# A change to a kernel

A Trainium2 kernel in raw Bass. Each change is traced through the code before it is run; then its result is given, and at the end why.

## The inputs

The reference program's inputs, by name, type and shape:

~~~text
x: float32 [32, 32, 256]
cond_2048: float32 [32, 256]
L0_cond_W_ih: float32 [256, 768]
L0_cond_W_hh: float32 [256, 768]
L0_cond_b_ih: float32 [768]
L0_cond_b_hh: float32 [768]
L0_attn_Wq: float32 [2048, 256]
L0_attn_Wk: float32 [2048, 256]
L0_attn_Wv: float32 [2048, 256]
L0_attn_Wo: float32 [256, 2048]
L0_attn_bo: float32 [256]
L0_cond2_b: float32 [256]
L0_ffn_router_w: float32 [8, 256]
L0_ffn_w1: float32 [8, 256, 128]
L0_ffn_w2: float32 [8, 256, 128]
L0_ffn_w3: float32 [8, 128, 256]
~~~

## The kernel

This version passes the check below. Parts that the changes do not touch are left out, as marked.

~~~python
from contextlib import ExitStack
import concourse.bass as bass
from concourse import mybir
F32 = mybir.dt.float32
F16 = mybir.dt.float16
U32 = mybir.dt.uint32
ALU = mybir.AluOpType
ACT = mybir.ActivationFunctionType
AX = mybir.AxisListType
P = 128
BATCH, STEPS, DIM = 32, 32, 256
TOKENS = BATCH * STEPS
KC = DIM // P
HEADS, HEAD_DIM = 32, 64
HALF = HEAD_DIM // 2
PER_GROUP = P // HALF
GROUPS = HEADS // PER_GROUP
CB = 4
CW = DIM // CB
TILE_B = P // STEPS
PAIR = 2 * STEPS
TILES = TOKENS // P
BH = BATCH // 2
TH = TOKENS // 2
# ... lines 25 to 28 left out
CH_GROUPS = DIM // CB
# ... lines 30 to 34 left out
HALF_FIRST = ((0, 0), (0, 1), (1, 0), (1, 1))
# ... lines 36 to 38 left out
X2_LAST = 4 * (GROUPS - 1)
# ... lines 40 to 61 left out
SPLIT_COLS = SPLIT_STEP * SPLITS
# ... lines 63 to 71 left out
def block_kernel(nc: bass.Bass, x_t, h0, w_ih, w_hh, gate_bias, w_first, w_qk, w_v, w_o, bo, tables, w_conv, conv_b, out):
    ctx = ExitStack()
    with ctx:
# ... lines 75 to 78 left out
        def sem(name):
            return ctx.enter_context(nc.semaphore(name))
# ... lines 81 to 83 left out
        xT = sb("xT", [P, KC, STEPS + 2, BATCH])
        x2 = sb("x2", [P, KC, BATCH, STEPS])
        hs_hi = sb("hs_hi", [P, KC, BATCH, STEPS], F16)
        hs_lo = sb("hs_lo", [P, KC, BATCH, STEPS], F16)
        w_gru = sb("w_gru", [P, 2, 3, KC, CB, CW])
# ... lines 89 to 91 left out
        bias16 = sb("bias16", [P, 4 * CW], F16)
        bias_s = sb("bias_s", [P, 4 * CW])
        ones16 = sb("ones16", [P, P], F16)
        warm = sb("warm", [P, 512], F16)
# ... lines 96 to 101 left out
        arena = sb("arena", [P, SPLIT_COLS])
        w_hi = sb("w_hi", [P, SPLIT_COLS], F16)
        w_lo = sb("w_lo", [P, SPLIT_COLS], F16)
        split_by = sb("split_by", [P, 1])
        raw_qk = sb("raw_qk", [P, QK_COLS])
        raw_v = sb("raw_v", [P, V_COLS])
        raw_o = sb("raw_o", [P, WO_COLS])
        tab = sb("tab", [P, TAB_COLS])
        bo_s = sb("bo_s", [P, KC])
        conv_bs = sb("conv_bs", [P, KC])
        k_bd = sb("k_bd", [P, HP, BATCH, 2, STEPS])
        conv_bd = sb("conv_bd", [P, CH_GROUPS, CB, STEPS, 2], F16)
        v_s = sb("v_s", [P, TILES, VW])
        soft = sb("soft", [P, 2, TILES_H * PER_GROUP, STEPS])
        stats = sb("stats", [P, 2, 3, TILES_H * PER_GROUP])
        turned = sb("turned", [P, 2, TILES_H * PER_GROUP, STEPS])
        p_bd = sb("p_bd", [P, 2, TILES_H * PER_GROUP, PAIR])
        o_hi = sb("o_hi", [P, HP, TOKENS], F16)
        o_lo = sb("o_lo", [P, HP, TOKENS], F16)
# ... lines 121 to 137 stand in the diff
        at = 3 * qk_cols
        gate_f = arena[:, at:at + 2 * QT].rearrange("p (u c) -> p u c", u=2)
        hid_f = arena[:, at + 2 * QT:at + 4 * QT].rearrange("p (u c) -> p u c", u=2)
        xc_hi = hs_hi[:, :, :, :].rearrange("p m a b -> p m (a b)")
        xc_lo = hs_lo[:, :, :, :].rearrange("p m a b -> p m (a b)")
        y_hi, y_lo = o_hi, o_lo
        hid_hi, hid_lo = (k_bd[:, n, :, :, :].rearrange("p b e t -> p (b e t)").bitcast(F16)[:, 0:2 * QT]
                          .rearrange("p (u c) -> p u c", u=2) for n in range(2))
        logits = sb("logits", [P, TILES, EXPERTS])
        top = sb("top", [P, TILES, 8])
        top_at = sb("top_at", [P, TILES, 8], U32)
        top_f = sb("top_f", [P, TILES, 8])
        route = sb("route", [P, TILES, 4])
        pick = sb("pick", [P, TILES, 3, EXPERTS])
        rot = [tab[:, n * STEPS:(n + 1) * STEPS] for n in range(ROT)]
        mask = tab[:, TAB_MASK:TAB_MASK + STEPS]
        ident = tab[:, TAB_IDENT:TAB_IDENT + P]
        iota = tab[:, TAB_IOTA:TAB_IOTA + EXPERTS]
        def qk_w(w, at, pair, k):
# ... lines 157 to 176 left out
        def attended_in(g, half):
            return ps_s if isinstance(g, int) and (g, half) == (GROUPS - 1, 1) else ps_o
        def attended_part(g, half, pair):
            return attended_in(g, half)[:, pair, :].rearrange("p (h n q) -> p h n q", h=HP, q=PAIR)
        def part_o(o, half, pair):
            return o[:, :, half * TH:(half + 1) * TH].rearrange("p h (n a q) -> p h n a q", a=2, q=PAIR)[:, :, :, pair, :]
# ... lines 183 to 213 left out
        reset_ready = sem("reset_ready")
        update_ready = sem("update_ready")
        reset_done = sem("reset_done")
        cand_summed = sem("cand_summed")
        cand_ready = sem("cand_ready")
        kept_ready = sem("kept_ready")
        kept_turned = sem("kept_turned")
        fresh_ready = sem("fresh_ready")
        fresh_turned = sem("fresh_turned")
        state_new = sem("state_new")
        state_ready = sem("state_ready")
        hs_hi_saved = sem("hs_hi_saved")
        hs_saved = sem("hs_saved")
        last_headed = sem("last_headed")
        last_split = sem("last_split")
        w_scaled = sem("w_scaled")
        w_headed = sem("w_headed")
        w_split = sem("w_split")
        x2_updated = sem("x2_updated")
# ... lines 233 to 239 stand in the diff
        v_w_ready = sem("v_w_ready")
        o_w_ready = sem("o_w_ready")
        v_projected = sem("v_projected")
        v_ready = sem("v_ready")
        scored = sem("scored")
        masked = sem("masked")
        max_ready = sem("max_ready")
        shifted = sem("shifted")
        exp_ready = sem("exp_ready")
        sum_ready = sem("sum_ready")
        rsum_ready = sem("rsum_ready")
        prob_ready = sem("prob_ready")
        prob_turned = sem("prob_turned")
        prob_spread = sem("prob_spread")
        attended = sem("attended")
        o_headed = sem("o_headed")
        o_split = sem("o_split")
        o_projected = sem("o_projected")
        conv_loaded = sem("conv_loaded")
        conv_w_headed = sem("conv_w_headed")
        conv_w_split = sem("conv_w_split")
        conv_zeroed = sem("conv_zeroed")
        conv_spread = [sem(f"conv_spread{m}") for m in range(KC)]
# ... lines 263 to 291 left out
        def _(sp):
            sp.dma_start(bias_raw[:, :], gate_bias).then_inc(bias_loaded, 16)
            sp.dma_start(wih, w_ih).then_inc(wih_loaded, 16)
            sp.dma_start(whh[:, R], w_hh[:, R]).then_inc(whh_loaded[0], 16)
            sp.dma_start(whh[:, N:Z + 1], w_hh[:, N:Z + 1]).then_inc(whh_loaded[1], 16)
            sp.dma_start(xT[:, :, X_FIRST:STEPS, :], x_t[:, :, X_FIRST:STEPS, :]).then_inc(x_loaded, 16)
            sp.wait_ge(update_gates, 2)
            for part in range(2):
                cut = (A_SPLIT_2 - A_SPLIT) * SPLIT_STEP
                cols = slice(cut) if part == 0 else slice(cut, SPLIT_COLS)
                sp.dma_start(arena[:, cols], w_first[:, cols]).then_inc(first_loaded[part], 16)
            sp.dma_start(tab[:, :], tables).then_inc(consts_loaded, 16)
            sp.dma_start(conv_bs[:, :], conv_b).then_inc(consts_loaded, 16)
            sp.dma_start(bo_s[:, :], bo).then_inc(consts_loaded, 16)
            def load(raw, w, at, loaded):
                sp.dma_start(raw[:, :], w[bass.ds(at, 1)].rearrange("o p c -> p (o c)")).then_inc(loaded, 16)
            load(raw_qk, w_qk, 0, qk_loaded)
            load(raw_v, w_v, 0, v_loaded)
            load(raw_o, w_o, 0, o_loaded)
            def swap(j, half, pair):
                sp.wait_ge(qk_sines, j * 4 + (2 * half + pair + 1))
# ... lines 313 to 324 stand in the diff
                if more:
                    sp.wait_ge(qk_w_ready, 2 * g + 2)
                    load(raw_qk, w_qk, g + 1, qk_loaded)
                sp.wait_ge(v_w_ready, g + 1)
                load(raw_v, w_v, g + 1, v_loaded)
                sp.wait_ge(o_w_ready, g + 2)
                load(raw_o, w_o, g + 1, o_loaded)
                swap(g + 2, 0, 0)
                swap(g + 2, 0, 1)
# ... lines 334 to 339 stand in the diff
            swap(1, 0, 1)
            with sp.Fori(0, GROUPS - 3) as g:
                group(g, True)
            group(GROUPS - 3, False)
            swap(GROUPS - 1, 1, 0)
            swap(GROUPS - 1, 1, 1)
            sp.wait_ge(conv_zeroed, 1)
            sp.wait_ge(conv_w_split, 1)
# ... lines 348 to 353 stand in the diff
                sp.dma_start(out[bass.ds(n, 1)].rearrange("o q p c -> p (o q) c"), out_f[:, bass.ds(n * QTILES, QTILES), :])\
                    .then_inc(stored, 16)
            for q in range(QTILES):
                sp.wait_ge(tile_done, q + 1)
                sp.dma_start(out[QUARTERS - 1, q], out_f[:, (QUARTERS - 1) * QTILES + q, :]).then_inc(stored, 16)
            sp.wait_ge(stored, 16 * (QUARTERS - 1 + QTILES))
        @block.tensor
        def _(pe):
            def three(ps, a_hi, a_lo, b_hi, b_lo, first, last):
                pe.matmul(ps, a_lo, b_hi, start=first, stop=False)
                pe.matmul(ps, a_hi, b_lo, start=False, stop=False)
                return pe.matmul(ps, a_hi, b_hi, start=False, stop=last)
            def add_input(bank, cols, gate, u):
                for k in range(KC):
                    for c in range(CB):
                        mm = pe.matmul(bank[BATCH * c:BATCH * (c + 1), cols], x_now[:, u, k, :], wih[:, gate, k, c, :],
                                       start=False, stop=False, skip_group_check=True)
                return mm
            def add_state(bank, cols, rows, w, ks=range(KC), last=True):
                for k in ks:
                    for c in range(CB):
                        mm = pe.matmul(bank[BATCH * c:BATCH * (c + 1), cols], rows[:, k, :], w[:, k, c, :],
                                       start=False, stop=last and k == KC - 1, skip_group_check=True)
                return mm
            def gru_inputs(t, u):
                pe.wait_ge(x_ready, t + 1)
                pe.wait_ge(cand_seeded, t + 1)
                add_input(ps_o[:, u, :], slice(0, CW), N, u)
                pe.wait_ge(update_seeded, t + 1)
                add_input(bank_z(u), slice(0, CW), Z, u)
                pe.wait_ge(reset_seeded, t + 1)
                add_input(ps_s[:, 0, :], slice(0, CW), R, u).then_inc(x_projected, 1)
            def gru_state(t, u):
                half = whh_half.rearrange("p n (k c g) -> p n k c g", k=KC, c=CB)
                pe.wait_ge(kept_turned, t + 1)
                add_state(ps_s[:, 0, :], slice(0, CW), by_batch(keptT), half[:, 0], last=False)
                add_state(ps_o[:, u, :], slice(CW, 2 * CW), by_batch(keptT), half[:, 1], last=False)
                pe.wait_ge(fresh_turned, t + 1)
                add_state(ps_s[:, 0, :], slice(0, CW), by_batch(freshT), whh[:, R]).then_inc(reset_gates, 1)
                add_state(ps_o[:, u, :], slice(CW, 2 * CW), by_batch(freshT), whh[:, N]).then_inc(cand_gates, 1)
                pe.wait_ge(state_ready, t + 1)
                add_state(bank_z(u), slice(0, CW), stateT[:, 1 - u], whh[:, Z]).then_inc(update_gates, 1)
            def project_part(pair, part, steps):
                cols = slice(part * P, part * P + P)
# ... lines 398 to 410 left out
            pe.wait_ge(ones_ready, CB)
# ... lines 412 to 420 left out
            for part in range(2):
                project_part(0, part, slice(0, STEPS - 2))
            pe.wait_ge(hs_saved, STEPS + 1)
            pe.wait_ge(last_split, 1)
            for part in range(2):
                mm = project_part(0, part, slice(STEPS - 2, STEPS))
            mm.then_inc(qk_projected, 1)
            pe.wait_ge(fresh_ready, STEPS + 1)
            for part in range(2):
                mm = project_part(1, part, slice(0, STEPS))
            mm.then_inc(qk_projected, 1)
            def project_qk(j, half, pairs=range(2)):
                at = QK1_AT if isinstance(j, int) and j == 1 else QK_AT
                for pair in pairs:
                    if half == 0 and not isinstance(j, int):
                        pe.wait_ge(qk_w_ready, j * 2 + (pair - 3))
                        pe.wait_ge(x2_updated, j * 4 + (pair - 1))
                    if half == 1 or (isinstance(j, int) and j == 1):
                        pe.wait_ge(qk_products, j * 4 + (2 * half + pair - 1))
                    for part in range(2):
                        for k in range(KC):
                            cols = slice(part * P, part * P + P)
# ... lines 443 to 447 left out
            def project_v(j, pairs=range(TILES // 2)):
                for n in pairs:
                    if n >= 2:
                        pe.wait_ge(v_ready, j * 4 + (n - 1))
                    elif not (isinstance(j, int) and j == 0):
                        pe.wait_ge(o_split, j * 4 + (n - 1))
                    for h in range(2):
                        tile = 2 * n + h
                        seqs = slice(tile * TILE_B, (tile + 1) * TILE_B)
                        for k in range(KC):
                            mm = three(ps_o[:, n % 2, h * VW:(h + 1) * VW],
                                       hs_hi[:, k, seqs, :], hs_lo[:, k, seqs, :],
                                       v_w(w_hi, k), v_w(w_lo, k), k == 0, k == KC - 1)
                    mm.then_inc(v_projected, 1)
            def score(g, half):
                pe.wait_ge(k_spread, g * 2 + (half + 1))
                pe.wait_ge(qk_rotated, g * 4 + (2 * half + 2))
                for tile in range(TILES_H):
                    for hp in range(HP):
                        for b in range(TILE_B):
                            seq = half * BH + tile * TILE_B + b
# ... lines 469 to 473 left out
            def attend(g, half):
# ... lines 475 to 481 left out
                for hp in range(HP):
                    for tile in range(TILES_H):
                        for e in range(2):
                            head = 2 * hp + e
                            at = (hp * TILES_H + tile) * PAIR
                            for pair in range(2):
                                rows = slice(PAIR * pair, PAIR * (pair + 1))
                                mm = pe.matmul(attended_in(g, half)[HEAD_DIM * e:HEAD_DIM * (e + 1), pair, at:at + PAIR],
                                               v_s[rows, half * TILES_H + tile, head * HEAD_DIM:(head + 1) * HEAD_DIM],
                                               p_bd[rows, half, tile * PER_GROUP + head, :], start=True, stop=True,
                                               skip_group_check=True)
                mm.then_inc(attended, 2)
            def project_o(g, order):
                pe.wait_ge(o_w_ready, g + 1)
                into, more = isinstance(g, int) and g == GROUPS - 1, isinstance(g, int) and g == GROUPS - 2
                for half, m in order:
                    if m == 0:
                        pe.wait_ge(o_split, g * 4 + (2 * half + 2))
                    if half == 0 and not into:
                        pe.wait_ge(qk_products, g * 4 + (7 + m))
                    for hp in range(HP):
                        at = (WO_LAST_AT if into else WO_AT) + hp * DIM + m * P
                        mm = three(ps_qk[:, 2 * m + half, :], w_hi[:, at:at + P], w_lo[:, at:at + P],
                                   o_hi[:, hp, half * TH:(half + 1) * TH], o_lo[:, hp, half * TH:(half + 1) * TH],
                                   hp == 0 and not into, hp == HP - 1 and not more)
                    mm.then_inc(o_projected, 1)
            def group(g):
                attend(g, 1)
                score(g + 1, 0)
                project_o(g, HALF_FIRST)
                score(g + 1, 1)
                project_qk(g + 2, 0)
                pe.wait_ge(v_w_ready, g + 1)
                project_v(g + 1)
                project_qk(g + 2, 1, range(1))
                attend(g + 1, 0)
                project_qk(g + 2, 1, range(1, 2))
            def last_groups(g):
# ... lines 520 to 530 stand in the diff
            pe.wait_ge(w_split, -(-W1_AT // SPLIT_STEP))
            project_qk(0, 1)
# ... lines 533 to 541 stand in the diff
            pe.wait_ge(w_split, SPLITS)
            with pe.Fori(0, GROUPS - 2) as g:
                group(g)
            last_groups(GROUPS - 2)
            def turn_residual(m, tiles):
                for tile in tiles:
                    a, b = divmod(tile % TILES_H * DIM + m * P, 512)
                    mm = pe.matmul((ps_s, ps_o)[tile // TILES_H][:, a, b:b + P], x2[:, m, tile * TILE_B:(tile + 1) * TILE_B, :],
                                   ident, start=True, stop=True)
                return mm
            def convolve(m):
                pe.wait_ge(conv_spread[m], CB * 16)
                pe.wait_ge(x_split, 2 * (m + 1))
                for d in range(STEPS):
                    w = conv_bd[:, m * STEPS + d].rearrange("p c t n -> p (c t) n")
                    cols = slice(d * BATCH, (d + 1) * BATCH)
                    a, b = divmod(d * BATCH, 512)
                    mm = three(ps_qk[:, 2 * m + a, b:b + BATCH], w[:, :, 0], w[:, :, 1],
                               xc_hi[:, m, cols], xc_lo[:, m, cols], True, True)
# ... lines 561 to 581 left out
            pe.wait_ge(x2_updated, X2_LAST + 2)
            turn_residual(0, range(TILES))
            convolve(0)
            pe.wait_ge(x2_updated, X2_LAST + 4)
# ... lines 586 to 626 left out
        def _(act):
            act.dma_start(state[:, :], h0).then_inc(h0_loaded, 16)
            act.dma_start(xT[:, :, 0:X_FIRST, :], x_t[:, :, 0:X_FIRST, :]).then_inc(x_first_loaded, 16)
# ... lines 630 to 638 left out
            for u in range(2):
                nc.scalar.activation(x_now[:, u, :, :], xT[:, :, u, :], ACT.Copy, scale=STATE_SCALE).then_inc(x_ready, 1)
# ... lines 641 to 651 left out
            for n, (part, gate) in enumerate(((0, R), (1, N))):
                act.wait_ge(whh_loaded[part], 16)
                last = nc.scalar.activation(whh_half[:, n], whh[:, gate].rearrange("p k c g -> p (k c g)"), ACT.Copy, scale=0.5)
            last.then_inc(kept_turned, 1)
            act.wait_ge(hs_saved, 2)
            def gru_steps(i, split):
                for u in range(2):
# ... lines 659 to 670 left out
                    nc.scalar.activation(x_now[:, u, :, :], xT[:, :, bass.ds(t + 2, 1), :].rearrange("p k o b -> p k (o b)"),
                                         ACT.Copy, scale=STATE_SCALE).then_inc(x_ready, 1)
                    if split and u == 0:
                        cols = bass.ds((i - A_SPLIT) * SPLIT_STEP, SPLIT_STEP)
                        nc.scalar.activation(w_hi[:, cols], arena[:, cols], ACT.Copy, scale=SPLIT).then_inc(w_headed, 1)
                if split:
                    nc.scalar.activation(arena[:, cols], arena[:, cols], ACT.Copy, scale=SPLIT).then_inc(w_scaled, 1)
# ... lines 678 to 692 left out
            for m in range(KC):
                nc.scalar.activation(x2[:, m, :, :], xT[:, m, 0:STEPS, :].rearrange("p t b -> p b t"), ACT.Identity,
                                     bias=bo_s[:, m:m + 1]).then_inc(x2_updated, 2)
            def spread_k(j, half):
                act.wait_ge(qk_rotated, j * 4 + (2 * half + 1))
                for e in range(2):
                    rows = slice(HEAD_DIM * e, HEAD_DIM * (e + 1))
                    last = nc.scalar.copy(k_bd[rows, :, half * BH:(half + 1) * BH, e, :],
                                          k_s[rows, :, half * BH:(half + 1) * BH, :])
                last.then_inc(k_spread, 1)
# ... lines 703 to 722 left out
            def take_v(j, pairs=range(TILES // 2)):
                for n in pairs:
                    act.wait_ge(v_projected, j * 4 + (n + 1))
                    nc.scalar.copy(v_s[:, 2 * n:2 * n + 2, :], ps_o[:, n % 2, :]).then_inc(v_ready, 1)
            def spread_p(g, half, blocks=range(TILE_B)):
                act.wait_ge(prob_turned, g * 2 + (half + 1))
                for b in blocks:
                    part = slice(STEPS * b, STEPS * (b + 1))
                    last = nc.scalar.copy(p_bd[part, half, :, STEPS * (b % 2):STEPS * (b % 2 + 1)], turned[part, half, :, :])
                if b == TILE_B - 1:
                    last.then_inc(prob_spread, 1)
            def group(g):
# ... lines 735 to 745 left out
                spread_p(g + 1, 0)
                exponent(g + 1, 1)
                take_v(g + 1)
                spread_p(g + 1, 1)
            def last_groups(g):
                head_o(g, 0)
                head_o(g, 1)
                spread_k(g + 1, 0)
                head_o(g, 2)
                head_o(g, 3)
                spread_k(g + 1, 1)
                head_v(g)
                head_w_o(g, WO_LAST_AT)
                exponent(g + 1, 0)
                spread_p(g + 1, 0, range(1))
                take_v(g + 1, range(1))
                spread_p(g + 1, 0, range(1, 2))
                take_v(g + 1, range(1, 2))
                exponent(g + 1, 1)
                spread_p(g + 1, 0, range(2, TILE_B))
                take_v(g + 1, range(2, 4))
                spread_p(g + 1, 1)
                for n in range(4):
                    head_o(g + 1, n)
            act.wait_ge(k_diag_zeroed, 1)
# ... lines 771 to 781 stand in the diff
            last_groups(GROUPS - 2)
            nc.scalar.preload_act_table(ACT.Silu)
            def xc(part, m, half):
                return part[:, m, :].rearrange("p (c b) -> p c b", b=BATCH)[:, :, half * BH:(half + 1) * BH]
            for m in range(KC):
                for half in range(2):
                    act.wait_ge(x_turned, 2 * m + half + 1)
                    nc.scalar.copy(xc(xc_hi, m, half), x_turned_f[:, m, :, half * BH:(half + 1) * BH]).then_inc(x_headed, 1)
            def head_y(n):
                m, a, b = Y_PIECES[n]
                act.wait_ge(y_turned, n + 1)
                nc.scalar.activation(y_hi[:, m, a * STEPS:b * STEPS], y_turned_f[:, m, a:b, :].rearrange("p b t -> p (b t)"),
                                     ACT.Identity, bias=conv_bs[:, m:m + 1]).then_inc(y_headed, 1)
            def take_residual(half):
                act.wait_ge(residual_turned, half + 1)
                bank = (ps_s, ps_o)[half]
                nc.scalar.copy(out_f[:, half * TILES_H:(half + 1) * TILES_H, :].rearrange("p n c -> p (n c)"),
                               bank[:, :, :].rearrange("p a c -> p (a c)")).then_inc(residual_ready, 1)
            take_residual(0)
# ... lines 801 to 827 left out
        def _(dve):
# ... lines 829 to 831 left out
            for c in range(CB):
                rows = slice(BATCH * c, BATCH * (c + 1))
                nc.vector.memset(ones16[rows, rows], 1.0).then_inc(ones_ready, 1)
# ... lines 835 to 849 left out
            with dve.Fori(0, A_LOOPS) as i:
                for u in range(2):
# ... lines 852 to 856 left out
                        .then_inc(reset_done, 1)
                    dve.wait_ge(reset_done, t + 1)
                    nc.vector.scalar_tensor_tensor(cand[:, 0, :], cand[:, 0, :], 0.5, ps_o[:, u, 0:CW], ALU.mult, ALU.add)\
                        .then_inc(cand_summed, 1)
                    dve.wait_ge(state_new, t + 1)
                    dve.wait_ge(update_ready, t + 1)
                    nc.vector.scalar_tensor_tensor(kept, update(u), 1.0, state[:, :], ALU.add, ALU.mult).then_inc(kept_ready, 1)
                    dve.wait_ge(kept_ready, t + 1)
                    nc.vector.transpose(keptT, kept).then_inc(kept_turned, 1)
                    dve.wait_ge(cand_ready, t + 1)
                    nc.vector.scalar_tensor_tensor(fresh[:, :], update(u), 1.0, cand[:, 1, :], ALU.subtract, ALU.mult)\
                        .then_inc(fresh_ready, 1)
                    dve.wait_ge(fresh_ready, t + 2)
                    nc.vector.transpose(freshT, fresh[:, :]).then_inc(fresh_turned, 1)
                    nc.vector.scalar_tensor_tensor(state[:, :], kept, 0.5, fresh[:, :], ALU.mult, ALU.add).then_inc(state_new, 1)
                    dve.wait_ge(hs_saved, t + 1)
                    dve.wait_ge(state_new, t + 2)
                    nc.vector.transpose(stateT[:, u, :, :].rearrange("p e b -> p (e b)"), state[:, :]).then_inc(state_ready, 1)
                    seed_cand(u)
# ... lines 876 to 889 stand in the diff
            def wide(a, half):
                return stats[:, half, a, :].rearrange("p (r o) -> p r o", o=1).broadcast_to([P, rows, STEPS])
            def softmax_front(g, half):
                dve.wait_ge(scored, g * 2 + (half + 1))
                nc.vector.tensor_tensor(scores(half), scores(half), over(mask, rows), ALU.add).then_inc(masked, 1)
                dve.wait_ge(masked, g * 2 + (half + 1))
                nc.vector.tensor_reduce(stats[:, half, 0, :], scores(half), AX.X, ALU.max).then_inc(max_ready, 1)
                dve.wait_ge(max_ready, g * 2 + (half + 1))
                nc.vector.tensor_tensor(soft[:, half, :, :], scores(half), wide(0, half), ALU.subtract).then_inc(shifted, 1)
            def normalize(g, half):
                dve.wait_ge(exp_ready, g * 2 + (half + 1))
                nc.vector.tensor_reduce(stats[:, half, 1, :], scores(half), AX.X, ALU.add).then_inc(sum_ready, 1)
                dve.wait_ge(sum_ready, g * 2 + (half + 1))
                nc.vector.reciprocal(stats[:, half, 2, :], stats[:, half, 1, :]).then_inc(rsum_ready, 1)
                dve.wait_ge(rsum_ready, g * 2 + (half + 1))
                nc.vector.tensor_tensor(soft[:, half, :, :], scores(half), wide(2, half), ALU.mult)\
                    .then_inc(prob_ready, 1)
            def turn_probs(g, half):
                dve.wait_ge(prob_ready, g * 2 + (half + 1))
# ... lines 909 to 912 left out
            def tail_o(g, n):
                half, pair = n // 2, n % 2
                dve.wait_ge(o_headed, g * 4 + (n + 1))
                nc.vector.tensor_tensor(part_o(o_lo, half, pair), attended_part(g, half, pair), part_o(o_hi, half, pair), ALU.subtract)\
                    .then_inc(o_split, 1)
            def add_o(g, n, order):
# ... lines 919 to 921 left out
                nc.vector.scalar_tensor_tensor(part, ps_qk[:, 2 * m + half, :], 1.0 / (SPLIT * SPLIT * STATE_SCALE), part,
                                               ALU.mult, ALU.add).then_inc(x2_updated, 1)
            def group(g):
# ... lines 925 to 930 left out
                dve.wait_ge(x2_updated, g * 4 + 4)
                for n in range(4):
                    add_o(g, n, HALF_FIRST)
# ... lines 934 to 952 left out
            nc.vector.tensor_tensor(hs_lo[:, :, :, STEPS - 1], stateT[:, 1, :, :], hs_hi[:, :, :, STEPS - 1], ALU.subtract)\
# ... lines 954 to 966 left out
            with dve.Fori(0, GROUPS - 2) as g:
                group(g)
            last_groups(GROUPS - 2)
            def turn_x(m, half, updates):
                seqs = slice(half * BH, (half + 1) * BH)
                dve.wait_ge(x2_updated, X2_LAST + updates)
                nc.vector.transpose(x_turned_f[:, m, :, seqs].rearrange("p c b -> p b c"), x2[:, m, seqs, :]).then_inc(x_turned, 1)
            def tail_x(m, half):
                seqs = slice(half * BH, (half + 1) * BH)
                dve.wait_ge(x_headed, 2 * m + half + 1)
                nc.vector.tensor_tensor(xc_lo[:, m, :].rearrange("p (c b) -> p c b", b=BATCH)[:, :, seqs], x_turned_f[:, m, :, seqs],
                                        xc_hi[:, m, :].rearrange("p (c b) -> p c b", b=BATCH)[:, :, seqs], ALU.subtract)\
# ... lines 979 to 985 left out
            def tail_y(n):
                m, a, b = Y_PIECES[n]
                cols = slice(a * STEPS, b * STEPS)
                dve.wait_ge(y_headed, n + 1)
                nc.vector.scalar_tensor_tensor(y_lo[:, m, cols], y_turned_f[:, m, a:b, :].rearrange("p b t -> p (b t)"),
                                               conv_bs[:, m:m + 1], y_hi[:, m, cols], ALU.add, ALU.subtract).then_inc(y_split, 1)
            dve.wait_ge(x2_updated, X2_LAST)
            add_o(GROUPS - 1, 0, CHANNELS_FIRST)
            turn_x(0, 0, 1)
            add_o(GROUPS - 1, 1, CHANNELS_FIRST)
            turn_x(0, 1, 2)
            tail_x(0, 0)
            add_o(GROUPS - 1, 2, CHANNELS_FIRST)
            tail_x(0, 1)
            add_o(GROUPS - 1, 3, CHANNELS_FIRST)
# ... lines 1001 to 1014 left out
            def find_top():
# ... lines 1016 to 1021 left out
                nc.vector.tensor_tensor(route[:, :, 0:1], top[:, :, 0:1], top[:, :, 1:2], ALU.subtract)\
# ... lines 1023 to 1054 left out
            def tail_hidden(n, e):
                dve.wait_ge(hidden_headed, n * EXPERTS + (e + 1))
                nc.vector.tensor_tensor(hid_lo[:, e % 2, :], hid_f[:, e % 2, :], hid_hi[:, e % 2, :], ALU.subtract)\
                    .then_inc(hidden_split, 1)
            def combine(n, e, contracted_by, first, tiles=range(QTILES)):
# ... lines 1060 to 1063 left out
                for q in tiles:
                    tile = bass.ds(n * QTILES + q, 1)
                    row = out_f[:, tile, :].rearrange("p o c -> p (o c)")
                    last = nc.vector.scalar_tensor_tensor(row, sums(e)[:, q * DIM:(q + 1) * DIM],
                                                          pick[:, tile, 2, e:e + 1].rearrange("p o c -> p (o c)"), row,
                                                          ALU.mult, ALU.add)
                if QTILES - 1 in tiles:
                    last.then_inc(combined, 1)
# ... lines 1072 to 1099 left out
                    at = (n, e - 2) if e >= 2 else (n - 1, EXPERTS + e - 2)
                    combine(*at, n * EXPERTS + (e - 1), False, range(1))
                    tail_hidden(n, e)
                    combine(*at, n * EXPERTS + (e - 1), False, range(1, QTILES))
            first_quarter()
            with dve.Fori(1, QUARTERS) as n:
                quarter(n)
            combine(QUARTERS - 1, EXPERTS - 2, TOTAL - 1, False)
            dve.wait_ge(combined, TOTAL - 1)
            for q in range(QTILES):
                tile = (QUARTERS - 1) * QTILES + q
                dve.wait_ge(contracted, TOTAL + q)
                nc.vector.scalar_tensor_tensor(out_f[:, tile, :], last_sums(q),
                                               pick[:, tile, 2, EXPERTS - 1:EXPERTS], out_f[:, tile, :],
                                               ALU.mult, ALU.add).then_inc(tile_done, 1)
        @block.gpsimd
        def _(pool):
            nc.gpsimd.memset(split_by[:, :], SPLIT).then_inc(hs_saved, 2)
            nc.gpsimd.memset(xT[:, :, STEPS:STEPS + 2, :], 0.0).then_inc(o_w_ready, 1)
# ... lines 1119 to 1128 stand in the diff
                hi = hs_hi[:, :, :, now].rearrange("p k b o -> p k (b o)")
                lo = hs_lo[:, :, :, now].rearrange("p k b o -> p k (b o)")
                nc.gpsimd.tensor_copy(hi, stateT[:, u, :, :]).then_inc(hs_hi_saved, 1)
                pool.wait_ge(hs_hi_saved, t + 1)
                nc.gpsimd.tensor_tensor(lo, stateT[:, u, :, :], hi, ALU.subtract).then_inc(hs_saved, 1)
            with pool.Fori(0, A_SPLIT + 1) as i:
                for u in range(2):
                    split_state(i * 2 + u, u)
            with pool.Fori(A_SPLIT + 1, A_SPLIT_END + 1) as i:
                cols = bass.ds((i - (A_SPLIT + 1)) * SPLIT_STEP, SPLIT_STEP)
                split_state(i * 2, 0)
                split_state(i * 2 + 1, 1)
                pool.wait_ge(w_headed, i - A_SPLIT)
                pool.wait_ge(w_scaled, i - A_SPLIT)
                nc.gpsimd.tensor_tensor(w_lo[:, cols], arena[:, cols], w_hi[:, cols], ALU.subtract).then_inc(w_split, 1)
            split_state(STEPS - 2, 0)
# ... lines 1145 to 1153 stand in the diff
                nc.gpsimd.tensor_tensor(raw, raw, by, ALU.mult).then_inc(w_scaled, 1)
                pool.wait_ge(w_scaled, order)
                nc.gpsimd.tensor_tensor(tail, raw, head, ALU.subtract).then_inc(ready, 1)
            def split_qk(pair, order):
                by = split_by[:, 0:1].rearrange("p (k c) -> p k c", k=1).broadcast_to([P, KC, DIM])
                split_weights(qk_half(raw_qk, 0, pair), qk_half(w_hi, QK_AT, pair), qk_half(w_lo, QK_AT, pair), by, order, qk_w_ready)
            def split_all(raw, at, order, ready):
                cols = raw.shape[1]
                split_weights(raw[:, :], w_hi[:, at:at + cols], w_lo[:, at:at + cols], split_by[:, 0:1].broadcast_to([P, cols]),
# ... lines 1163 to 1173 stand in the diff
                split_qk(0, order + 1)
                add_products(g + 1, 1, 0)
                add_products(g + 1, 1, 1)
                split_qk(1, order + 2)
                split_all(raw_v, V_AT, order + 3, v_w_ready)
                split_all(raw_o, WO_AT, order + 4, o_w_ready)
                if last:
                    split_conv(0)
                add_products(g + 2, 0, 0)
            for half in range(2):
                for pair in range(2):
                    add_products(0, half, pair)
            pool.wait_ge(k_spread, 1)
            add_products(1, 0, 0)
            with pool.Fori(0, GROUPS - 3) as g:
                group(g, g * 4 + SPLITS)
            group(GROUPS - 3, 4 * (GROUPS - 3) + SPLITS, last=True)
# ... lines 1191 to 1198 stand in the diff
    angle = (np.arange(STEPS, dtype=np.float32)[None, :] * inv[:, None]).astype(np.float32)
    cos, sin = np.cos(angle).astype(np.float32), np.sin(angle).astype(np.float32)
    t = np.zeros((P, TAB_COLS), np.float32)
    for pair, scale in enumerate((1.0 / (SPLIT * STATE_SCALE), HEAD_DIM ** -0.5 / (SPLIT * STATE_SCALE))):
        for n, table in enumerate((np.concatenate([cos, cos]), np.concatenate([sin, -sin]))):
            at = (2 * pair + n) * STEPS
            t[:, at:at + STEPS] = np.tile(table * np.float32(scale), (P // HEAD_DIM, 1))
    q, k = np.arange(P)[:, None] % STEPS, np.arange(STEPS)[None, :]
    t[:, TAB_MASK:TAB_MASK + STEPS] = np.where(q >= k, 0.0, -1e30)
    t[:, TAB_IDENT:TAB_IDENT + P] = np.eye(P)
    t[:, TAB_IOTA:] = np.arange(EXPERTS)
    return t
def kernel(**inputs):
    import numpy as np
    import concourse.bacc as _bacc
    from concourse.bass_utils import run_bass_kernel_spmd as _run
    a = {n: np.asarray(v) for n, v in inputs.items()}
    con = np.ascontiguousarray
    x_t = con(a["x"].transpose(2, 1, 0).reshape(KC, P, STEPS, BATCH).transpose(1, 0, 2, 3))
    h0 = con(a["cond_2048"].reshape(BATCH, CB, CW).transpose(1, 0, 2).reshape(P, CW))
    w_ih = con(a["L0_cond_W_ih"].reshape(KC, P, 3, CB, CW).transpose(1, 2, 0, 3, 4)[:, [0, 2, 1]])
    def state_rows(w):
        return w.reshape(CB, KC, 32, -1).transpose(0, 2, 1, 3).reshape(P, KC, -1)
    w_hh = con(state_rows(a["L0_cond_W_hh"]).reshape(P, KC, 3, CB, CW).transpose(0, 2, 1, 3, 4)[:, [0, 2, 1]])
    bi, bh = (a[n].reshape(3, CB, CW) for n in ("L0_cond_b_ih", "L0_cond_b_hh"))
    biases = np.zeros((CB, 2, 4 * CW), np.float32)
# ... lines 1225 to 1228 left out
    gate_bias = np.zeros((CB, BATCH, 4 * CW + 2), np.float32)
# ... lines 1230 to 1235 left out
    def row_chunks(w):
        return con(np.stack([state_rows(m.T) for m in w]).reshape(GROUPS, P, -1))
    w_qk = row_chunks(np.concatenate([a[f"L0_attn_W{n}"].reshape(GROUPS, DIM, DIM) for n in "kq"], 1))
    w_v = row_chunks(a["L0_attn_Wv"].reshape(GROUPS, VW, DIM))
    w_o = con(a["L0_attn_Wo"].T.reshape(GROUPS, HP, P, DIM).transpose(0, 2, 1, 3).reshape(GROUPS, P, WO_COLS))
# ... lines 1241 to 1249 left out
    w_conv = con(w_conv.reshape(STEPS, KC, CB, STEPS, STEPS).transpose(2, 0, 1, 3, 4).reshape(P, CH_GROUPS, STEPS))
# ... lines 1251 to 1264 left out
~~~

## The check

Each version is built for the chip and then run in the instruction-level simulator with its race detector on. The run must end, and the outputs must be finite and agree with the reference within bounds. A version can fail by a data race, a semaphore race, a deadlock, NaN or inf, wrong values, a read of memory that it has not written, or a refusal by the build. The simulator fills memory that was never written with NaN and refuses most reads of bytes that still belong to an earlier tile. The race detector takes semaphore waits and drains, with what follows from them, as order. Queue order serves between TensorE's matmuls and transposes, except in the row-tile case below; on another engine it does not order a compute instruction's write after an earlier compute instruction's read, whatever the distance. It also counts as data races, when nothing orders them, two engines on one PSUM bank and 32-partition quadrant, reads included; two matmuls from different row tiles of one tiling mode into one bank and quadrant; and two Pool instructions in which different Q7 cores both read or both write the same 16 partitions, the cores being counted from each operand's start partition. A wait on an engine's compute instruction covers its earlier compute instructions. Most reads of SBUF or PSUM bytes last written under another tensor's name are refused, padding included.

## Change 1, to the kernel above

~~~diff
--- before.py
+++ after.py
@@ -121,17 +121,19 @@
         qk_cols = 2 * TOKENS
         q_s = arena[:, 0:qk_cols].rearrange("p (a b t) -> p a b t", a=2, b=BATCH)
         k_s = arena[:, qk_cols:2 * qk_cols].rearrange("p (a b t) -> p a b t", a=2, b=BATCH)
-        prods = arena[:, 2 * qk_cols:4 * qk_cols].rearrange("p (u n c) -> p u n c", u=2, n=2)
+        prods = [arena[:, 2 * qk_cols:4 * qk_cols].rearrange("p (u n c) -> p u n c", u=2, n=2),
+                 conv_bd[:, CH_GROUPS // 2:CH_GROUPS].rearrange("p g c t n -> p (g c t n)").bitcast(F32)
+                 .rearrange("p (u n c) -> p u n c", u=2, n=2)]
         gru_room = turned[:, :, :, :].rearrange("p a r t -> p (a r t)")
         keptT, freshT = (gru_room[:, n * CW:(n + 1) * CW] for n in range(2))
         whh_half = soft[:, :, :, :].rearrange("p a r t -> p a (r t)")[:, :, 0:KC * CB * CW]
         def by_batch(a):
             return a.rearrange("p (k b) -> p k b", k=KC)
         gru_weights = w_gru[:, :, :, :, :, :].rearrange("p a n k c g -> p (a n k c g)")
-        swapped = gru_weights[:, 0:4 * TH].rearrange("p (u c) -> p u c", u=2)
+        swapped = [a[:, 0:4 * TH].rearrange("p (u c) -> p u c", u=2)
+                   for a in (gru_weights, xT[:, :, :, :].rearrange("p k t b -> p (k t b)"))]
         conv_raw = gru_weights[:, 4 * TH:4 * TH + STEPS * STEPS].rearrange("p (g t) -> p g t", g=STEPS)
-        conv_w = xT[:, :, :, :].rearrange("p k t b -> p (k t b)")[:, 0:CH_GROUPS * STEPS].bitcast(F16)\
-            .rearrange("p (g t n) -> p g t n", g=CH_GROUPS, n=2)
+        conv_w = arena[:, 4 * qk_cols:4 * qk_cols + STEPS * STEPS].bitcast(F16).rearrange("p (g t n) -> p g t n", g=STEPS, n=2)
         x_turned_f = arena[:, 0:qk_cols].rearrange("p (m c b) -> p m c b", m=KC, b=BATCH)
         y_turned_f = arena[:, qk_cols:2 * qk_cols].rearrange("p (m b t) -> p m b t", m=KC, b=BATCH)
         out_f = arena[:, 2 * qk_cols:3 * qk_cols].rearrange("p (n c) -> p n c", n=TILES)
@@ -233,7 +235,7 @@
         qk_projected = sem("qk_projected")
         qk_sines = sem("qk_sines")
         qk_products = sem("qk_products")
-        qk_swapped = [sem(f"qk_swapped{pair}") for pair in range(2)]
+        qk_swapped = [[sem(f"qk_swapped{half}{pair}") for pair in range(2)] for half in range(2)]
         qk_rotated = sem("qk_rotated")
         k_spread = sem("k_spread")
         qk_w_ready = sem("qk_w_ready")
@@ -313,12 +315,12 @@
                 for head in range(2):
                     for a in range(2):
                         into, of = (HEAD_DIM * head + HALF * h for h in (a, 1 - a))
-                        sp.dma_start(swapped[into:into + HALF, pair, :], prods[of:of + HALF, pair, 1, :])\
-                            .then_inc(qk_swapped[pair], 16)
+                        sp.dma_start(swapped[half][into:into + HALF, pair, :], prods[half][of:of + HALF, pair, 1, :])\
+                            .then_inc(qk_swapped[half][pair], 16)
             def spread_conv(m):
                 for c in range(CB):
                     rows, groups = slice(STEPS * c, STEPS * (c + 1)), slice(m * STEPS, (m + 1) * STEPS)
-                    sp.dma_start(conv_bd[rows, groups, c], conv_w[rows, groups]).then_inc(conv_spread[m], 16)
+                    sp.dma_start(conv_bd[rows, groups, c], conv_w[rows]).then_inc(conv_spread[m], 16)
             def group(g, more):
                 swap(g + 1, 1, 0)
                 swap(g + 1, 1, 1)
@@ -334,6 +336,8 @@
             sp.wait_ge(update_gates, STEPS)
             sp.dma_start(conv_raw, w_conv[:, 0:STEPS]).then_inc(conv_loaded, 16)
             for half in range(2):
+                if half == 1:
+                    sp.wait_ge(x2_updated, 4)
                 for pair in range(2):
                     swap(0, half, pair)
             swap(1, 0, 0)
@@ -348,6 +352,7 @@
             sp.dma_start(conv_raw, w_conv[:, STEPS:2 * STEPS]).then_inc(conv_loaded, 16)
             spread_conv(0)
             sp.wait_ge(conv_w_split, 2)
+            sp.wait_ge(conv_zeroed, 2)
             spread_conv(1)
             with sp.Fori(0, QUARTERS - 1) as n:
                 sp.wait_ge(combined, n * EXPERTS + EXPERTS)
@@ -520,11 +525,11 @@
                 attend(g, 1)
                 score(g + 1, 0)
                 pe.wait_ge(x2_updated, g * 4 + 4)
-                project_o(g, HALF_FIRST[0:2])
+                project_o(g, HALF_FIRST)
+                pe.wait_ge(v_w_ready, g + 1)
+                project_v(g + 1, range(1))
                 score(g + 1, 1)
-                pe.wait_ge(v_w_ready, g + 1)
-                project_v(g + 1)
-                project_o(g, HALF_FIRST[2:4])
+                project_v(g + 1, range(1, 4))
                 attend(g + 1, 0)
                 attend(g + 1, 1)
                 project_o(g + 1, CHANNELS_FIRST)
@@ -533,9 +538,8 @@
             project_qk(1, 0, range(1))
             score(0, 0)
             project_qk(1, 0, range(1, 2))
-            project_v(0, range(2))
+            project_v(0)
             score(0, 1)
-            project_v(0, range(2, 4))
             project_qk(1, 1, range(1))
             attend(0, 0)
             project_qk(1, 1, range(1, 2))
@@ -771,11 +775,12 @@
             spread_k(0, 0)
             spread_k(0, 1)
             exponent(0, 0)
-            take_v(0, range(2))
+            take_v(0, range(3))
             act.wait_ge(pool_set, 1)
-            spread_p(0, 0)
+            spread_p(0, 0, range(2))
+            take_v(0, range(3, 4))
+            spread_p(0, 0, range(2, TILE_B))
             exponent(0, 1)
-            take_v(0, range(2, 4))
             spread_p(0, 1)
             with act.Fori(0, GROUPS - 2) as g:
                 group(g)
@@ -876,14 +881,11 @@
             def rotate(j, half, pair):
                 n = 2 * half + pair
                 dve.wait_ge(qk_projected, j * 4 + (n + 1))
-                if isinstance(j, int) and j == 0:
-                    if n >= 2:
-                        dve.wait_ge(qk_rotated, n - 1)
-                else:
-                    dve.wait_ge(qk_rotated, j * 4 + (n - 1))
+                if not (isinstance(j, int) and j == 0):
+                    dve.wait_ge(qk_rotated, j * 4 + (n - 3))
                 cos, sin = rot[2 * pair:2 * pair + 2]
                 src = ps_qk[:, 2 * pair:2 * pair + 2, :].rearrange("p a (r t) -> p (a r) t", t=STEPS)
-                into = prods[:, pair, :, :].rearrange("p n (r t) -> p n r t", t=STEPS)
+                into = prods[half][:, pair, :, :].rearrange("p n (r t) -> p n r t", t=STEPS)
                 nc.vector.tensor_tensor(into[:, 1], src, over(sin, 2 * BH), ALU.mult).then_inc(qk_sines, 1)
                 nc.vector.tensor_tensor(into[:, 0], src, over(cos, 2 * BH), ALU.mult).then_inc(qk_products, 1)
             rows = TILES_H * PER_GROUP
@@ -1119,10 +1121,10 @@
             nc.gpsimd.memset(p_bd[:, :, :, :], 0.0).then_inc(pool_set, 1)
             nc.gpsimd.memset(k_bd[:, :, :, :, :], 0.0).then_inc(k_diag_zeroed, 1)
             pool.wait_ge(k_diag_zeroed, 1)
-            for m in range(KC):
+            def zero_conv(m):
                 groups = conv_bd[:, m * STEPS:(m + 1) * STEPS].rearrange("p g c t n -> p (g c t n)").bitcast(F32)
-                last = nc.gpsimd.memset(groups, 0.0)
-            last.then_inc(conv_zeroed, 1)
+                nc.gpsimd.memset(groups, 0.0).then_inc(conv_zeroed, 1)
+            zero_conv(0)
             def split_state(t, u):
                 now = bass.ds(t, 1)
                 pool.wait_ge(state_ready, t + 2)
@@ -1145,9 +1147,9 @@
             def add_products(j, half, pair):
                 n = 2 * half + pair
                 pool.wait_ge(qk_products, j * 4 + (n + 1))
-                pool.wait_ge(qk_swapped[pair], (j * 2 + (half + 1)) * 64)
+                pool.wait_ge(qk_swapped[half][pair], (j + 1) * 64)
                 into = (k_s, q_s)[pair][:, :, half * BH:(half + 1) * BH, :].rearrange("p a b t -> p a (b t)")
-                cosines, sines = (a.rearrange("p (a c) -> p a c", a=2) for a in (prods[:, pair, 0, :], swapped[:, pair, :]))
+                cosines, sines = (a.rearrange("p (a c) -> p a c", a=2) for a in (prods[half][:, pair, 0, :], swapped[half][:, pair, :]))
                 nc.gpsimd.tensor_tensor(into, cosines, sines, ALU.add).then_inc(qk_rotated, 1)
             def split_weights(raw, head, tail, by, order, ready):
                 pool.wait_ge(w_headed, order)
@@ -1163,11 +1165,11 @@
                               order, ready)
             def split_conv(m):
                 pool.wait_ge(conv_loaded, 16 * (m + 1))
-                pool.wait_ge(x2_updated, 4)
-                groups = slice(m * STEPS, (m + 1) * STEPS)
-                nc.gpsimd.tensor_copy(conv_w[:, groups, :, 0], conv_raw).then_inc(conv_w_headed, 1)
+                if m == 1:
+                    pool.wait_ge(conv_spread[0], CB * 16)
+                nc.gpsimd.tensor_copy(conv_w[:, :, :, 0], conv_raw).then_inc(conv_w_headed, 1)
                 pool.wait_ge(conv_w_headed, m + 1)
-                nc.gpsimd.tensor_tensor(conv_w[:, groups, :, 1], conv_raw, conv_w[:, groups, :, 0], ALU.subtract)\
+                nc.gpsimd.tensor_tensor(conv_w[:, :, :, 1], conv_raw, conv_w[:, :, :, 0], ALU.subtract)\
                     .then_inc(conv_w_split, 1)
             def group(g, order, last=False):
                 add_products(g + 1, 0, 1)
@@ -1191,8 +1193,10 @@
             add_products(GROUPS - 1, 0, 1)
             add_products(GROUPS - 1, 1, 0)
             add_products(GROUPS - 1, 1, 1)
+            pool.wait_ge(qk_rotated, 4 * GROUPS)
             split_all(raw_v, V_AT, 4 * (GROUPS - 2) + SPLITS + 1, v_w_ready)
             split_all(raw_o, WO_LAST_AT, 4 * (GROUPS - 2) + SPLITS + 2, o_w_ready)
+            zero_conv(1)
             split_conv(1)
 def _tables(np):
     inv = (1.0 / 10000.0 ** (np.arange(0, HEAD_DIM, 2, dtype=np.float32) / np.float32(HEAD_DIM))).astype(np.float32)
~~~

### Trace

1. The hunks, in order.
 - Names: `prods` and `swapped` become two-entry lists. `prods[1]` lies on groups 32..63 of `conv_bd`, `swapped[1]` lies on `xT`, and `conv_w` moves to `arena` at `4 * qk_cols`, now for one `m` at a time.
 - `qk_swapped` becomes 2 x 2 semaphores.
 - SP: `swap` takes the half's buffers; `spread_conv` reads the whole `conv_w`; `x2_updated >= 4` is added before swap(0,1,*), and `conv_zeroed >= 2` before `spread_conv(1)`.
 - PE: reordering in `last_groups` and in the preamble.
 - ACT: reordering of `take_v` and `spread_p`.
 - DVE: `rotate` changes its wait and target.
 - Pool: `zero_conv` split in two, `add_products` waits, `split_conv` waits, and a `qk_rotated` wait with `zero_conv(1)` at the end.

2. Shapes. `qk_cols` = 2048, so `prods[0]` is arena columns 4096..8191. A `conv_bd` group holds 4·32·2 = 256 F16, so 32 groups give 8192 F16 = 4096 F32 = 2·2·1024, as needed. `xT` has 2·34·32 = 2176 columns against 4·TH = 2048. `conv_w` takes arena 8192..9215; 1024 F32 give 2048 F16 = 32·32·2. A spread moves [32, 32, 32, 2] on both sides. SPLIT_COLS is `SPLIT_STEP * SPLITS`, and both factors are on left-out lines, so whether arena reaches 9216 cannot be read; it must reach 8192 for the old `prods`. No printed line contradicts the larger extent. The views keep their tensors' names, so no foreign name arises.

3. Does `rotate` overwrite `prods[half]` too early? `dve.wait_ge(qk_rotated, j * 4 + (n - 3))`: for j=1, n=0 it is 1, add_products(0,0,0); for n=3 it is 4, add_products(0,1,1). For j=7, n=2 it is 27 = 6·4+2+1, add_products(6,1,0). Each is the previous reader of the same half and pair. That reader had itself waited for the four swap DMAs, so the DMA reads are over too. At j=0, n=2 and 3 write `conv_bd` groups 32..63, which nothing printed has touched since the early zeroing now covers only `zero_conv(0)`, groups 0..31. Closed.

4. Does a swap overwrite `swapped[half]` while Pool still reads it? swap(j,half,pair) waits `qk_sines` j·4+n+1, from a rotate that waited for add_products(j-1,half,pair). The semaphores get 4·16 = 64 per j, and Pool waits (j+1)·64; the next j's increments start only after that read. For j=0 the `gru_weights` side keeps `update_gates >= STEPS`.

5. `xT` at j=0, half 1. ACT reads it last in `nc.scalar.activation(x2[:, m, :, :], xT[:, m, 0:STEPS, :]...)`, adding 2 for each of two m. `sp.wait_ge(x2_updated, 4)` therefore covers both, and ACT's earlier `x_now` reads. DVE's `add_o` also increments, but only after DVE's own `dve.wait_ge(x2_updated, g * 4 + 4)`, so the value 4 is met only by those two. Could the wait close a cycle? `x2` precedes `spread_k(0, 0)` in ACT's order; the printed ACT work before it belongs to the GRU and needs no swap(0,1). Lines 678 to 692 are left out. The DMA writes all 128 rows: `into` takes 0, 32, 64 and 96 for each pair, so no unwritten byte is read.

6. Did the stricter old `rotate` wait protect `q_s` and `k_s`? add_products(1,0,0) has `pool.wait_ge(k_spread, 1)`. add_products(1,0,1) needs `qk_products` 6, from project_qk(1,0,range(1,2)), issued after score(0,0); matmuls complete in program order by the Trainium skill's TensorEngine page, so the q_s read is done. add_products(1,1,0) follows project_qk(1,1,range(1)), after score(0,1), which itself waited `k_spread` 2. In the loop project_qk(g+2,*) follows score(g+1,1). Closed without the old wait.

7. `conv_w` in arena. Pool's split_conv(0) writes columns that Pool's splitting read, and Pool's queue does not order a write after a read. PE waits `w_split >= SPLITS` before its loop, later projections lead to `qk_products`, and Pool waits on those before group(GROUPS-3) reaches `split_conv(0)`. ACT's accesses were covered by `w_headed` and `w_scaled`. The dropped `x2_updated` wait protected `xT`, no longer written here. For m=1, `conv_spread[0]` ≥ 64 covers SP's reads, and SP had waited `conv_w_split` 1, which covers Pool's own read of plane 0. The `conv_raw` reload also follows `conv_w_split` 1. No cycle: `spread_conv(0)` needs only the first split, `conv_zeroed` 1 and swaps already done.

8. `zero_conv(1)` on `conv_bd` after `prods[1]`. Its last readers are add_products(7,1,*) and their swap DMAs. `pool.wait_ge(qk_rotated, 4 * GROUPS)` waits for 32, Pool's own last addition; that addition had waited for the DMAs and for DVE's products. SP then waits `conv_zeroed` 2 before `spread_conv(1)`, so the fill precedes the scatter. The Pool operands here start at partition 0, so cores stay on their own partitions.

9. PE's start. project_v(0) runs n=0..3 before score(0,1). n=2 waits `v_ready` 1 and n=3 waits 2. ACT's `take_v(0, range(3))` comes after exponent(0,0), which needs only score(0,0), already issued. Does PE need anything behind ACT's `spread_p`? No: `v_ready` 2 is enough for PE to reach score(0,1). `take_v(0, range(3, 4))` needs `v_projected` 4, which PE then supplies. spread_p's increment fires only in the piece that ends with b=3.

10. PE's `last_groups`, g=6. project_o(6, all four): half 0 waits `qk_products` 31 and 32, the rotates of (7,1,0) and (7,1,1), whose source is `ps_qk[:, 2 * pair:2 * pair + 2]`; so banks 1 and 3 for half 1 are free as well. Half 1 waits `o_split` 28. ACT does head_o(6,2) and (6,3) before `spread_k(g + 1, 1)`, so score(7,1) is not needed on ACT's side. DVE's order in `last_groups` is left out; group uses this same PE order, and printed waits show no cycle. project_v(7, n=0) waits `o_split` 27, the reader of ps_o bank 0; n=1 waits 28; n=2 and 3 wait `v_ready` 29 and 30, from take_v pieces that precede exponent(7,1) on ACT. `v_w_ready` 7 is awaited before the first of them. The v_s writes follow `v_projected`, behind attend(6,1) in PE order.

11. Late tenants of arena: `out_f` and `gate_f` overlap only `prods[0]`, whose last reads precede `qk_rotated` 30 and therefore score(7,0). `conv_w` lies above them.

12. Weighing. The riskiest new access is `prods[1]` over `conv_bd`, zeroed late; `pool.wait_ge(qk_rotated, 4 * GROUPS)` and `sp.wait_ge(conv_zeroed, 2)` close it. The reuse of `xT` is closed by `sp.wait_ge(x2_updated, 4)`. The remaining doubts are arena's length and DVE's unseen order in `last_groups`. No printed line leads to a failure, so a pass is the forecast.

Verdict before the run: it passes the check (chance of passing: 80 in 100).

### Result

The version passed the check.

## Why change 1 passed

A near version failed with a semaphore race:

~~~text
SemaphoreRace: SP (I-80) increments semaphore 153:qk_swapped0 from 64 to 80 and is not ordered after Pool (I-3350)'s wait for it >= 64, which can be met by SP (I-69) (incremented it to 16), SP (I-70) (incremented it to 32), SP (I-71) (incremented it to 48), SP (I-72) (incremented it to 64) and also by SP (I-70) (incremented it to 32), SP (I-71) (incremented it to 48), SP (I-72) (incremented it to 64) and this update: on hardware the wait may pass after either.
~~~

From that version to this one:

~~~diff
--- before.py
+++ after.py
@@ -236,5 +236,5 @@
         qk_sines = sem("qk_sines")
         qk_products = sem("qk_products")
-        qk_swapped = [sem(f"qk_swapped{pair}") for pair in range(2)]
+        qk_swapped = [[sem(f"qk_swapped{half}{pair}") for pair in range(2)] for half in range(2)]
         qk_rotated = sem("qk_rotated")
         k_spread = sem("k_spread")
@@ -317,5 +317,5 @@
                         into, of = (HEAD_DIM * head + HALF * h for h in (a, 1 - a))
                         sp.dma_start(swapped[half][into:into + HALF, pair, :], prods[half][of:of + HALF, pair, 1, :])\
-                            .then_inc(qk_swapped[pair], 16)
+                            .then_inc(qk_swapped[half][pair], 16)
             def spread_conv(m):
                 for c in range(CB):
@@ -1148,5 +1148,5 @@
                 n = 2 * half + pair
                 pool.wait_ge(qk_products, j * 4 + (n + 1))
-                pool.wait_ge(qk_swapped[pair], (j * 2 + (half + 1)) * 64)
+                pool.wait_ge(qk_swapped[half][pair], (j + 1) * 64)
                 into = (k_s, q_s)[pair][:, :, half * BH:(half + 1) * BH, :].rearrange("p a b t -> p a (b t)")
                 cosines, sines = (a.rearrange("p (a c) -> p a c", a=2) for a in (prods[half][:, pair, 0, :], swapped[half][:, pair, :]))
~~~

The place that could break most easily is the count on the swap semaphores. Change 1 gives each half its own `prods` and `swapped`, and `rotate` now waits only `qk_rotated, j * 4 + (n - 3)`, the same half's addition one j earlier, and at j=0 it has no `qk_rotated` wait. The old `n - 1` wait held half 1's sines, and so its swap, until half 0's addition of that pair had passed its wait.

With that gone, both halves' DMAs for one pair can be in flight together. In the near version they share `qk_swapped[pair]`. Its message says so: the SP increment "from 64 to 80" is not ordered after Pool's wait for `>= 64`, and three of the first four DMAs plus this one reach 64 too. That fifth increment is likely the first DMA of swap(0,1,0). Pool could then add from `swapped[0]` before one of its four blocks landed; in the message's second case it is that of I-69.

The rule comes from the message, and the Trainium skill's DMA page agrees: two DMAs in flight on one semaphore can satisfy a wait before the first has landed.

The lines `.then_inc(qk_swapped[half][pair], 16)` and `pool.wait_ge(qk_swapped[half][pair], (j + 1) * 64)` keep it right: each semaphore gets 4·16 = 64 per j, and the next j's swap follows a `rotate` that waited for the previous addition.

On a chip. No chip run of this version is shown, and a pass in the simulator leaves that open.

The trace in hindsight. The forecast was right. Step 4 decided it: per half and pair, 64 per j, with the next j's increments starting only after the earlier addition. It did not name the shared-semaphore hazard that the split of `qk_swapped` removes; step 3 supplies the ordering behind it. The pass settles, for the checker, the doubt about arena's length in step 2 and DVE's unseen order in step 10; both rested on left-out lines, as did step 5's note on lines 678 to 692.

To carry over. When a change double-buffers a DMA's target and loosens the wait that kept the two transfers apart, check that each buffer in flight has its own semaphore and that its next increments follow either the wait on the previous ones or those previous increments themselves.
